# A change to a kernel

A Trainium2 kernel in Tile for eight cores. Each change is traced through the code before it is run; then its result is given, and at the end why.

## The inputs

From the reference program:

~~~python
kernel_name = 'mk_decoder_preln_d1_seqx_r2_f0b5b6'
~~~

The reference program's inputs, by name, type and shape, before any split over the cores:

~~~text
x: bfloat16 [2, 2048, 512]
ctx_1024: bfloat16 [2, 77, 512]
L0_attn_W_q: bfloat16 [512, 512]
L0_attn_W_k: bfloat16 [512, 512]
L0_attn_W_v: bfloat16 [512, 512]
L0_attn_W_o: bfloat16 [512, 512]
L0_ffn_weights: bfloat16 [512, 512]
L0_ffn_scale: bfloat16 [512]
L0_ffn_bias: bfloat16 [512]
~~~

## The kernel

This version passes the check below.

~~~python
import ml_dtypes
import numpy as np
import concourse.bass as bass
from concourse import mybir
B, S, D, H, DK, FC = 2, 2048, 512, 16, 32, 77
EPS = 1e-5
GELU_A = 0.044715
GELU_C = 1.5957691216057308
NPT = 22
def input_shard_spec():
    heads = (("core_b", "hbm"), None)
    return {
        "x": ("core_a", None, None),
        "ctx_1024": ("core_a", None, None),
        "L0_attn_W_q": heads,
        "L0_attn_W_k": heads,
        "L0_attn_W_v": heads,
    }
def _tables():
    inv = 1.0 / 10000.0 ** (np.arange(0, DK, 2, dtype=np.float32) / DK)
    ang = np.arange(S, dtype=np.float32)[None, :] * inv[:, None].astype(np.float32)
    cos = np.repeat(np.cos(ang), 2, axis=0)
    sin = np.repeat(np.sin(ang), 2, axis=0)
    sin[0::2] *= -1.0
    t = np.stack([np.tile(cos, (4, 1)), np.tile(sin, (4, 1))], axis=1)
    t = t.reshape(128, 2, 4, 512).transpose(2, 0, 1, 3)
    return np.ascontiguousarray(t).astype(np.float16)
class Clock:
    LAT = 0.2
    def __init__(self):
        self.t = {"pe": 0.0, "act": 0.0, "dve": 0.0, "pool": 0.0}
        self.mode = None
    def op(self, eng, cost, ready=0.0):
        start = max(self.t[eng], ready + self.LAT)
        self.t[eng] = start + cost
        return self.t[eng]
    def pe(self, cols, mode, ready=0.0):
        start = max(self.t["pe"] + (0.11 if mode != self.mode else 0.0), ready + self.LAT)
        self.mode = mode
        self.t["pe"] = start + cols / 1950.0
        return self.t["pe"]
def kernel(tc, ins, outs):
    nc = tc.nc
    bf, f32, f16 = mybir.dt.bfloat16, mybir.dt.float32, mybir.dt.float16
    AF, ALU, ET = mybir.ActivationFunctionType, mybir.AluOpType, mybir.EngineType
    x, ctx = ins["x"], ins["ctx_1024"]
    out = outs[0]
    group = [list(range(8))]
    ck = Clock()
    rope_d = nc.inline_tensor(_tables(), name="rope_tables")
    cst = np.zeros((128, 256), np.float32)
    cst[:, :128] = np.eye(128)
    cst[np.arange(128), 128 + (np.arange(128) ^ 1)] = 1.0
    cst_d = nc.inline_tensor(cst.astype(ml_dtypes.bfloat16), name="const_mats")
    pid_pe = nc.tensor.partition_id()
    pid_sp = nc.sync.partition_id()
    slot0 = nc.tensor.snap((pid_pe // 4) * 4)
    tok0 = nc.sync.snap((pid_sp % 4) * 128)
    with (
        tc.manual_schedule(engines={ET.PE, ET.Activation, ET.DVE, ET.Pool, ET.SP}),
        tc.sbuf_pool(name="const", bufs=1) as cp,
        tc.sbuf_pool(name="xin", bufs=2) as xp,
        tc.sbuf_pool(name="work", bufs=2) as wp,
        tc.sbuf_pool(name="once", bufs=1) as w1,
        tc.sbuf_pool(name="pt", bufs=NPT) as pp,
        tc.psum_pool(name="sps", bufs=2) as sps,
        tc.psum_pool(name="ops", bufs=1) as ops,
        tc.psum_pool(name="mps", bufs=2) as mps,
    ):
        V_, A_, G_, T_ = nc.vector, nc.scalar, nc.gpsimd, nc.tensor
        xg = [cp.tile([128, 4, 512], bf, name=f"xg{grp}") for grp in range(4)]
        rope = [cp.tile([128, 2, 512], f16, name=f"rope{grp}") for grp in range(4)]
        cmat = cp.tile([128, 256], bf, name="cmat")
        ident, pswap = cmat[:, 0:128], cmat[:, 128:256]
        for n in range(4):
            nc.sync.dma_start(out=xg[0][:, n, :], in_=x[0, n * 128 : (n + 1) * 128, :])
        wraw = {}
        A_.dma_start(out=cmat[:], in_=cst_d[:, :])
        for nm in ("q", "k", "v"):
            wraw[nm] = cp.tile([128, 512], bf, name=f"w{nm}")
            A_.dma_start(out=wraw[nm][:], in_=ins[f"L0_attn_W_{nm}"][:, :])
        A_.dma_start(out=rope[0][:], in_=rope_d[0])
        A_.preload_act_table_set("natural_log_exp_and_others")
        for grp in range(1, 4):
            nc.sync.dma_start(
                out=xg[grp][:],
                in_=x[0, grp * 512 : (grp + 1) * 512, :].rearrange("(n p) d -> p n d", p=128),
            )
            nc.sync.dma_start(out=rope[grp][:], in_=rope_d[grp])
        wo_raw = cp.tile([128, 4, 512], bf, name="wo_raw")
        nc.sync.dma_start(out=wo_raw[:], in_=ins["L0_attn_W_o"][:, :].rearrange("(n p) d -> p n d", p=128))
        wf_raw = cp.tile([128, 4, 512], bf, name="wf_raw")
        nc.sync.dma_start(out=wf_raw[:], in_=ins["L0_ffn_weights"][:, :].rearrange("(n p) d -> p n d", p=128))
        ctx_sb = cp.tile([FC, 512], bf, name="ctx_sb")
        nc.sync.dma_start(out=ctx_sb[:], in_=ctx[0, :, :])
        fscale = cp.tile([128, 4], bf, name="fscale")
        with nc.allow_non_contiguous_dma("small per-row scale"):
            nc.sync.dma_start(out=fscale[:], in_=ins["L0_ffn_scale"][:].rearrange("(n p) -> p n", p=128))
        biasb = cp.tile([128, 512], bf, name="biasb")
        nc.sync.dma_start(out=biasb[:], in_=ins["L0_ffn_bias"][:].unsqueeze(0).to_broadcast([128, 512]))
        xown = []
        for j in range(4):
            t = cp.tile([128, 512], bf, name=f"xown{j}")
            nc.sync.dma_start(out=t[:], in_=x[0, bass.ds(tok0 + j * 512, 128), :])
            xown.append(t)
        dummy = cp.tile([128, 512], bf, name="dummy")
        V_.memset(dummy[:], 0.5)
        epsc = cp.tile([128, 1], f32, name="epsc")
        V_.memset(epsc[:], EPS)
        ones = cp.tile([128, 32], bf, name="ones")
        V_.memset(ones[:], 1.0)
        neghalf = cp.tile([128, 4], f32, name="neghalf")
        G_.memset(neghalf[:], -0.5)
        masks, pads, zero1 = [], [], cp.tile([128, 1], f32, name="zero1")
        G_.memset(zero1[:], 0.0)
        for m in range(2):
            t = cp.tile([128, 1], f32, name=f"mask{m}")
            for r in range(4):
                G_.memset(t[32 * r : 32 * r + 32, :], 1.0 if r % 2 == m else 0.0)
            masks.append(t)
        for m in range(2):
            t = cp.tile([128, 1], f32, name=f"pad{m}")
            G_.memset(t[:], 0.0)
            for i in range(2):
                r = 64 * i + 32 * (1 - m)
                G_.memset(t[r : r + 1, :], 1.0)
            pads.append(t)
        def warm(n):
            w = mps.tile([128, 512], f32, name="m")
            for _ in range(n):
                T_.matmul(w[:], dummy[:, 0:128], dummy[:], start=True, stop=True)
        warm(6)
        xT = [cp.tile([128, 4, 512], bf, name=f"xT{grp}") for grp in range(4)]
        KZ = [[cp.tile([128, 512], bf, name=f"K{p}_{g}") for p in range(2)] for g in range(4)]
        QZ = [[cp.tile([128, 512], bf, name=f"Q{p}_{g}") for p in range(2)] for g in range(4)]
        V = [cp.tile([128, 4, 128], bf, name=f"V{grp}") for grp in range(4)]
        mv = [cp.tile([128, 4, 2], f32, name=f"mv{grp}") for grp in range(4)]
        nb = [cp.tile([128, 4], f32, name=f"nb{grp}") for grp in range(4)]
        rs = [cp.tile([128, 4], f32, name=f"rs{grp}") for grp in range(4)]
        def stats(grp, n):
            st = wp.tile([128, 6], f32, name="st")
            V_.bn_stats(st[:], xg[grp][:, n, :])
            V_.bn_aggr(mv[grp][:, n, :], st[:])
        def masked(eng, dst, src, m, is_k, sl=slice(0, 512)):
            eng.tensor_scalar(dst[:, sl], src, masks[m][:, 0:1], (pads[m] if is_k else zero1)[:, 0:1], ALU.mult, ALU.add)
        wT = {}
        def wtrans(nm):
            if nm == "v":
                ps = mps.tile([128, 4, 128], bf, name="m")
                for dt in range(4):
                    T_.transpose(ps[:, dt, :], wraw[nm][:, dt * 128 : (dt + 1) * 128], ident)
                t = cp.tile([128, 4, 128], bf, name="wTv")
            else:
                ps = sps.tile([128, 4, 256], f32, name="s")
                for dt in range(4):
                    T_.matmul(ps[:, dt, :], wraw[nm][:, dt * 128 : (dt + 1) * 128], cmat[:], start=True, stop=True)
                t = cp.tile([128, 4, 256], bf, name=f"wT{nm}")
            wT[nm] = t
            return ps, t
        def ln_exp(lo, hi):
            lv = wp.tile([128, 4], f32, name="lv")
            A_.activation(lv[:, lo:hi], mv[0][:, lo:hi, 1], AF.Ln, bias=epsc[:, 0:1])
            A_.activation(rs[0][:, lo:hi], lv[:, lo:hi], AF.Exp, scale=-0.5)
        xh = {}
        def normalise_x(eng, grp, n):
            t = wp.tile([128, 512], bf, name=f"xh{n % 2}")
            if eng is V_:
                V_.tensor_scalar(t[:], xg[grp][:, n, :], mv[grp][:, n, 0:1], rs[grp][:, n : n + 1], ALU.subtract, ALU.mult)
            else:
                G_.tensor_scalar(t[:], xg[grp][:, n, :], rs[grp][:, n : n + 1], nb[grp][:, n : n + 1], ALU.mult, ALU.add)
            xh[grp, n] = t
        def neg_mean_rstd(grp, lo, hi):
            G_.tensor_tensor(out=nb[grp][:, lo:hi], in0=mv[grp][:, lo:hi, 0], in1=rs[grp][:, lo:hi], op=ALU.mult)
            G_.tensor_scalar(nb[grp][:, lo:hi], nb[grp][:, lo:hi], -1.0, 0.0, ALU.mult, ALU.add)
        def xtrans(grp, n):
            ps = mps.tile([128, 4, 128], bf, name="m")
            for dt in range(4):
                T_.transpose(ps[:, dt, :], xh[grp, n][:, dt * 128 : (dt + 1) * 128], ident)
            return ps
        def evac_x(eng, ps, grp, n):
            dst = xT[grp][:, :, n * 128 : (n + 1) * 128]
            if eng is A_:
                A_.activation(dst, ps[:], AF.Copy)
            else:
                V_.tensor_copy(dst, ps[:])
        for n in range(4):
            stats(0, n)
        psq, tq = wtrans("q")
        psk, tk = wtrans("k")
        ln_exp(0, 2)
        A_.activation(tq[:], psq[:], AF.Copy)
        neg_mean_rstd(0, 1, 2)
        normalise_x(G_, 0, 1)
        normalise_x(V_, 0, 0)
        ln_exp(2, 4)
        A_.activation(tk[:], psk[:], AF.Copy)
        normalise_x(V_, 0, 2)
        normalise_x(V_, 0, 3)
        p = xtrans(0, 0)
        evac_x(V_, p, 0, 0)
        p = xtrans(0, 1)
        evac_x(V_, p, 0, 1)
        p = xtrans(0, 2)
        evac_x(A_, p, 0, 2)
        p = xtrans(0, 3)
        evac_x(V_, p, 0, 3)
        psv, tv = wtrans("v")
        A_.activation(tv[:], psv[:], AF.Copy)
        stats(1, 0)
        stats(1, 1)
        def rot0(nm, sl):
            res = []
            for half in range(2):
                t = ops.tile([128, 2, 512], f32, name="O") if nm == "k" and False else mps.tile([128, 512], f32, name="m")
                for dt in range(4):
                    T_.matmul(t[:, sl], wT[nm][:, dt, half * 128 : half * 128 + 128], xT[0][:, dt, sl], start=dt == 0, stop=dt == 3)
                r = wp.tile([128, 512], bf, name=f"t{half + 1}")
                V_.tensor_tensor(out=r[:, sl], in0=t[:, sl], in1=rope[0][:, half, sl], op=ALU.mult)
                res.append(r)
            return res
        full, k0, k1 = slice(0, 512), slice(0, 128), slice(128, 512)
        a, b = rot0("q", full)
        qf = wp.tile([128, 512], bf, name="qkf")
        V_.tensor_tensor(out=qf[:], in0=a[:], in1=b[:], op=ALU.add)
        masked(G_, QZ[0][1], qf[:], 1, False)
        A_.activation(QZ[0][0][:], qf[:], AF.Copy, scale=masks[0][:, 0:1])
        a, b = rot0("k", k0)
        kf = wp.tile([128, 512], bf, name="qkf")
        V_.tensor_tensor(out=kf[:, k0], in0=a[:, k0], in1=b[:, k0], op=ALU.add)
        masked(V_, KZ[0][0], kf[:, k0], 0, True, k0)
        masked(V_, KZ[0][1], kf[:, k0], 1, True, k0)
        a, b = rot0("k", k1)
        V_.tensor_tensor(out=kf[:, k1], in0=a[:, k1], in1=b[:, k1], op=ALU.add)
        masked(G_, KZ[0][0], kf[:, k1], 0, True, k1)
        masked(G_, KZ[0][1], kf[:, k1], 1, True, k1)
        ck.t.update(pe=0.0, act=0.0, dve=1.3, pool=2.2)
        k_ready = [2.2, 1e9, 1e9, 1e9]
        q_ready = [0.0, 1e9, 1e9, 1e9]
        v_ready = [1e9] * 4
        def rotary(nm, grp):
            p1 = mps.tile([128, 512], f32, name="m")
            for dt in range(4):
                T_.matmul(p1[:], wT[nm][:, dt, 0:128], xT[grp][:, dt, :], start=dt == 0, stop=dt == 3)
            e = ck.pe(2048, "f")
            ps = wp.tile([128, 512], bf, name="p1s")
            V_.tensor_copy(ps[:], p1[:])
            e = ck.op("dve", 0.6, e)
            t1 = wp.tile([128, 512], bf, name="t1")
            V_.tensor_tensor(out=t1[:], in0=ps[:], in1=rope[grp][:, 0, :], op=ALU.mult)
            ck.op("dve", 0.335, e)
            yield e, 512
            p2 = mps.tile([128, 512], f32, name="m")
            T_.matmul(p2[:], pswap, ps[:], start=True, stop=True)
            e = ck.pe(512, "f", e)
            t2 = wp.tile([128, 512], bf, name="t2")
            V_.tensor_tensor(out=t2[:], in0=p2[:], in1=rope[grp][:, 1, :], op=ALU.mult)
            e = ck.op("dve", 0.6, e)
            full = wp.tile([128, 512], bf, name="qkf")
            V_.tensor_tensor(out=full[:], in0=t1[:], in1=t2[:], op=ALU.add)
            e = ck.op("dve", 0.335, e)
            dst = (KZ if nm == "k" else QZ)[grp]
            for m in range(2):
                masked(G_, dst[m], full[:], m, nm == "k")
                e = ck.op("pool", 0.75, e)
            (k_ready if nm == "k" else q_ready)[grp] = e
        def v_part(grp):
            ps = mps.tile([128, 4, 128], f32, name="m")
            for n in range(4):
                if n == 2:
                    yield ck.t["pe"], 1024
                for dt in range(4):
                    T_.matmul(ps[:, n, :], xT[grp][:, dt, n * 128 : (n + 1) * 128], wT["v"][:, dt, :], start=dt == 0, stop=dt == 3)
                e = ck.pe(512, "f")
            V_.tensor_copy(V[grp][:], ps[:])
            v_ready[grp] = ck.op("dve", 0.6, e)
        def group_task(grp):
            for n in range(2 if grp == 1 else 0, 4):
                stats(grp, n)
                e = ck.op("dve", 0.68)
            ve = wp.tile([128, 4], f32, name="ve")
            G_.tensor_scalar(ve[:], mv[grp][:, :, 1], 1.0, EPS, ALU.mult, ALU.add)
            G_.tensor_tensor(out=rs[grp][:], in0=ve[:], in1=neghalf[:], op=ALU.pow)
            neg_mean_rstd(grp, 0, 4)
            e = ck.op("pool", 1.4, e)
            r = {}
            for n in range(4):
                eng = G_ if n % 2 else V_
                normalise_x(eng, grp, n)
                r[n] = ck.op("pool" if n % 2 else "dve", 0.75 if n % 2 else 0.33, e)
            for n in (0, 2, 1, 3):
                yield r[n], 512
                ps = xtrans(grp, n)
                e = ck.pe(512, "f", r[n])
                evac_x(V_, ps, grp, n)
                e = ck.op("dve", 0.335, e)
            yield e, 2048
            yield from rotary("k", grp)
            yield ck.t["pe"], 1024
            yield from v_part(grp)
        def v0_task():
            yield 0.0, 1024
            yield from v_part(0)
        def q_task(grp):
            yield 0.0, 2048
            yield from rotary("q", grp)
        late = {}
        def evac_t(dst, src, cols):
            V_.tensor_copy(dst, src)
            return ck.op("dve", 0.065 + cols * 0.52 / 1000)
        def wo_task():
            woT = cp.tile([128, 4, 512], bf, name="woT")
            for g in range(4):
                yield 0.0, 512
                ps = mps.tile([128, 4, 128], bf, name="m")
                for m in range(4):
                    T_.transpose(ps[:, m, :], wo_raw[:, m, g * 128 : (g + 1) * 128], ident)
                ck.pe(512, "f")
                evac_t(woT[:, g, :], ps[:].rearrange("p a b -> p (a b)"), 512)
            late["woT"] = woT
        def wf_task():
            sg = w1.tile([128, 4, 512], bf, name="sgn")
            fs = cp.tile([128, 4], f32, name="fs32")
            fn = cp.tile([128, 4], f32, name="fsn")
            V_.tensor_copy(fs[:], fscale[:])
            V_.tensor_scalar(fn[:], fs[:], -1.0, None, ALU.mult)
            V_.tensor_scalar(fs[:], fs[:], 2.0, None, ALU.mult)
            for n in range(4):
                V_.tensor_scalar(sg[:, n, :], wf_raw[:, n, :], 0.0, fs[:, n : n + 1], ALU.is_ge, ALU.mult)
                V_.tensor_scalar(sg[:, n, :], sg[:, n, :], fn[:, n : n + 1], None, ALU.add)
                e = ck.op("dve", 0.66)
            wfT = cp.tile([128, 4, 512], bf, name="wfT")
            for dt in range(4):
                yield e, 512
                ps = mps.tile([128, 4, 128], bf, name="m")
                for n in range(4):
                    T_.transpose(ps[:, n, :], sg[:, n, dt * 128 : (dt + 1) * 128], ident)
                ck.pe(512, "f")
                evac_t(wfT[:, dt, :], ps[:].rearrange("p a b -> p (a b)"), 512)
            late["wfT"] = wfT
        def ctx_task():
            yield 0.0, 512
            cT = cp.tile([128, 4, FC], bf, name="cT")
            ps = mps.tile([128, 4, 128], bf, name="m")
            for dt in range(4):
                T_.transpose(ps[:, dt, 0:FC], ctx_sb[:, dt * 128 : (dt + 1) * 128], ident[0:FC, 0:FC])
            ck.pe(512, "f")
            evac_t(cT[:], ps[:, :, 0:FC], 4 * FC)
            late["cT"] = cT
        def layer_norm(src, final):
            st = wp.tile([128, 6], f32, name="lst")
            V_.bn_stats(st[:], src[:])
            m = wp.tile([128, 2], f32, name="lmv")
            V_.bn_aggr(m[:], st[:])
            e = ck.op("dve", 0.68)
            r = wp.tile([128, 1], f32, name="lrs")
            if final:
                lv = wp.tile([128, 1], f32, name="llv")
                A_.activation(lv[:], m[:, 1:2], AF.Ln, bias=epsc[:, 0:1])
                A_.activation(r[:], lv[:], AF.Exp, scale=-0.5)
            else:
                ve = wp.tile([128, 1], f32, name="lve")
                G_.tensor_scalar(ve[:], m[:, 1:2], 1.0, EPS, ALU.mult, ALU.add)
                G_.tensor_tensor(out=r[:], in0=ve[:], in1=neghalf[:, 0:1], op=ALU.pow)
                e = ck.op("pool", 0.6, e)
            xn = wp.tile([128, 512], bf, name="lxn")
            V_.tensor_scalar(xn[:], src[:], m[:, 0:1], r[:, 0:1], ALU.subtract, ALU.mult)
            e = ck.op("dve", 0.33, e)
            yield e, 512
            ps = mps.tile([128, 4, 128], bf, name="m")
            for dt in range(4):
                T_.transpose(ps[:, dt, :], xn[:, dt * 128 : (dt + 1) * 128], ident)
            e = ck.pe(512, "f", e)
            xt = wp.tile([128, 4, 128], bf, name="lxt")
            V_.tensor_copy(xt[:], ps[:])
            e = ck.op("dve", 0.33, e)
            return xt, e
        def tail(j, rcv, ready, final=False):
            yield ready, 2048
            wo = mps.tile([128, 512], f32, name="m")
            for g in range(4):
                T_.matmul(wo[:], rcv[:, bass.ds(slot0 + g, 1), :], late["woT"][:, g, :], start=g == 0, stop=g == 3)
            e = ck.pe(2048, "f", ready)
            x1 = wp.tile([128, 512], bf, name="x1")
            V_.tensor_tensor(out=x1[:], in0=wo[:], in1=xown[j][:], op=ALU.add)
            ck.op("dve", 0.6, e)
            xt, e = yield from layer_norm(x1, final)
            yield e, 512
            hp = mps.tile([128, 128], f32, name="m")
            for dt in range(4):
                T_.matmul(hp[:FC, :], late["cT"][:, dt, :], xt[:, dt, :], start=dt == 0, stop=dt == 3)
            e = ck.pe(512, "f", e)
            h = wp.tile([128, 128], f32, name="h")
            V_.tensor_copy(h[:FC], hp[:FC])
            u = wp.tile([128, 128], f32, name="u")
            V_.tensor_tensor(out=u[:FC], in0=h[:FC], in1=h[:FC], op=ALU.mult)
            V_.scalar_tensor_tensor(out=u[:FC], in0=u[:FC], scalar=1.0 / GELU_A, in1=h[:FC], op0=ALU.add, op1=ALU.mult)
            e = ck.op("dve", 0.6, e)
            if not final:
                while ck.t["act"] < e and not state.get("drain"):
                    yield e, 0
            A_.activation(u[:FC], u[:FC], AF.Exp, scale=-GELU_C * GELU_A)
            e = ck.op("act", 0.2, e)
            V_.tensor_scalar(u[:FC], u[:FC], 1.0, None, ALU.add)
            V_.reciprocal(u[:FC], u[:FC])
            g = wp.tile([128, 128], bf, name="g")
            V_.tensor_tensor(out=g[:FC], in0=u[:FC], in1=h[:FC], op=ALU.mult)
            e = ck.op("dve", 1.2, e)
            yield e, 512
            op = mps.tile([128, 512], f32, name="m")
            T_.matmul(op[:], g[:FC, :], ctx_sb[:], start=True, stop=True)
            e = ck.pe(512, "f", e)
            x2 = wp.tile([128, 512], bf, name="x2")
            V_.tensor_tensor(out=x2[:], in0=op[:], in1=x1[:], op=ALU.add)
            ck.op("dve", 0.6, e)
            xt, e = yield from layer_norm(x2, final)
            yield e, 2048
            yp = mps.tile([128, 512], f32, name="m")
            for dt in range(4):
                T_.matmul(yp[:], xt[:, dt, :], late["wfT"][:, dt, :], start=dt == 0, stop=dt == 3)
            e = ck.pe(2048, "f", e)
            y = wp.tile([128, 512], bf, name="y")
            V_.tensor_tensor(out=y[:], in0=yp[:], in1=biasb[:], op=ALU.add)
            V_.tensor_scalar(y[:], y[:], 100.0, -100.0, ALU.min, ALU.max)
            yo = xp.tile([128, 512], bf, name="yo")
            V_.tensor_tensor(out=yo[:], in0=x2[:], in1=y[:], op=ALU.add)
            ck.op("dve", 1.2, e)
            ev = xp.tile([128, 8, 512], bf, name="ev")
            with tc.collective(replica_groups=group, shared_outs=[ev[:]], sems=1) as cc:
                cc.remote_dma_broadcast_einops(ev[:], yo[:], remote_sem=cc.sems[0], repeat="R p f -> S p R f")
                cc.wait_inc(cc.sems[0], 16, acquire=[ev[:]])
            for b in range(2):
                nc.sync.dma_start(
                    out=out[b, j * 512 : (j + 1) * 512, :].rearrange("(r p) f -> p r f", p=128), in_=ev[:, 4 * b : 4 * b + 4, :]
                )
        def normalise(j, o, e, final):
            r = w1.tile([128, 512], f32, name="rcp")
            snd = xp.tile([128, 8, 128], bf, name="snd")
            half = snd[:, 0:4, :].rearrange("p a b -> p (a b)")
            if not final:
                od = w1.tile([128, 2, 512], f32, name="od")
                V_.tensor_copy(od[:], o[:])
                e = ck.op("dve", 1.13, e)
                o = od
                V_.reciprocal(r[:], o[:, 1, :])
                ck.op("dve", 3.3)
            else:
                lr = w1.tile([128, 512], f32, name="lr")
                A_.activation(lr[:], o[:, 1, :], AF.Ln)
                A_.activation(r[:], lr[:], AF.Exp, scale=-1.0)
            V_.tensor_tensor(out=half, in0=o[:, 0, :], in1=r[:], op=ALU.mult)
            V_.tensor_copy(snd[:, 4:8, :], snd[:, 0:4, :])
            e = ck.op("dve", 0.95)
            rcv = xp.tile([128, 8, 128], bf, name="rcv")
            with tc.collective(replica_groups=group, shared_outs=[rcv[:]], sems=1) as cc:
                cc.remote_dma_broadcast_einops(rcv[:], snd[:], remote_sem=cc.sems[0], rearrange="R p S f -> S p R f")
                cc.wait_inc(cc.sems[0], 16, acquire=[rcv[:]])
            return rcv, e + 5.0
        tasks = [v0_task(), group_task(1), group_task(2), group_task(3), q_task(1), wo_task(), q_task(2), wf_task(), ctx_task(), q_task(3)]
        pending = {"want": None, "gen": None}
        Ptile, exp_end = {}, {}
        avq = []
        state = {"O": None, "o_free": 0.0}
        def task_head():
            while pending["want"] is None and tasks:
                g = tasks[0]
                try:
                    pending["want"] = next(g)
                except StopIteration:
                    tasks.pop(0)
            return pending["want"]
        def run_task():
            g = tasks[0]
            pending["want"] = None
            try:
                pending["want"] = next(g)
            except StopIteration:
                tasks.pop(0)
        def av_ready(j, kt):
            e = max(exp_end[j, kt, 0], exp_end[j, kt, 1], v_ready[kt // 4])
            return max(e, state["o_free"]) if kt == 0 else e
        def emit_av():
            j, kt = avq.pop(0)
            e = av_ready(j, kt)
            if kt == 0:
                state["O"] = ops.tile([128, 2, 512], f32, name="O")
            O = state["O"]
            kg, kn = kt // 4, kt % 4
            for which in range(2):
                for h in range(4):
                    lhsT = V[kg][:, kn, 32 * h : 32 * h + 32] if which == 0 else ones[:]
                    T_.matmul(
                        O[32 * h : 32 * h + 32, which, :], lhsT, Ptile[j, kt, h % 2][:, h // 2, :],
                        start=kt == 0, stop=kt == 15, tile_position=(0, 32 * h), skip_group_check=True,
                    )
                e2 = ck.pe(512, "c", e)
            if kt == 15:
                rcv, ready = normalise(j, O, e2, j == 3)
                state["o_free"] = ready - 5.0 - 0.95 - 3.3
                tasks.append(tail(j, rcv, ready, j == 3))
        def fill(limit):
            while True:
                now = ck.t["pe"]
                if now >= limit:
                    return
                h = task_head()
                if h and h[0] + ck.LAT <= now + 0.05 and now + h[1] / 1950.0 + 0.1 <= limit + 0.35:
                    run_task()
                    continue
                if avq and av_ready(*avq[0]) + ck.LAT <= now + 0.05 and now + 0.64 <= limit + 0.35:
                    emit_av()
                    continue
                nxt = [v for v in ([h[0]] if h else []) + ([av_ready(*avq[0])] if avq else []) if now < v + ck.LAT < limit]
                if not nxt:
                    return
                ck.t["pe"] = min(nxt) + ck.LAT
        hist = []
        for j in range(4):
            for kt in range(16):
                kg, kn = kt // 4, kt % 4
                for p in range(2):
                    need = max(k_ready[kg] if kt != 0 else 0.0, q_ready[j])
                    guard = 0
                    while need > ck.t["pe"] + 0.3 and guard < 400:
                        guard += 1
                        before = ck.t["pe"]
                        fill(max(before + 0.3, min(need, before + 1.0)))
                        need = max(k_ready[kg] if kt != 0 else 0.0, q_ready[j])
                        ck.t["pe"] = max(ck.t["pe"], before + 0.2)
                    s = sps.tile([128, 2, 512], f32, name="s")
                    for i in range(2):
                        r = 64 * i
                        T_.matmul(
                            s[:, i, :], KZ[kg][p][r : r + 64, kn * 128 : (kn + 1) * 128], QZ[j][p][r : r + 64, :],
                            start=True, stop=True, tile_position=(r, 0),
                        )
                    e = ck.pe(512, "r", hist[-2] if len(hist) > 1 else 0.0)
                    pt = pp.tile([128, 2, 512], bf, name="pt")
                    A_.activation(pt[:], s[:], AF.Exp, scale=DK ** -0.5)
                    e = ck.op("act", 0.904, e)
                    hist.append(e)
                    exp_end[j, kt, p] = e
                    Ptile[j, kt, p] = pt
                    if p == 1:
                        avq.append((j, kt))
                    while len(avq) > NPT // 2 - 2:
                        emit_av()
                    if j == 3 and kt == 15 and p == 1:
                        break
                    fill(hist[-2] + ck.LAT if len(hist) > 1 else ck.t["pe"])
        state["drain"] = True
        while len(avq) > 1:
            if av_ready(*avq[0]) <= ck.t["pe"] or not task_head():
                emit_av()
            else:
                run_task()
        while avq:
            emit_av()
        while task_head():
            run_task()
~~~

## The check

Each version is built for the chip and then run in the instruction-level simulator with its race detector on. The run must end, and the outputs must be finite and agree with the reference within bounds. A version can fail by a data race, a semaphore race, a deadlock, NaN or inf, wrong values, a read of memory that it has not written, or a refusal by the build. The simulator fills memory that was never written with NaN and refuses most reads of bytes that still belong to an earlier tile. Tile gives a tile its slot at its first write; tiles of one tag take their slots in the order in which the code first writes them, while other ready work may be reordered; a deadlock over slots is found when the kernel is built. The race detector takes semaphore waits and drains, with what follows from them, as order. Queue order serves between TensorE's matmuls and transposes, except in the row-tile case below; on another engine it does not order a compute instruction's write after an earlier compute instruction's read, whatever the distance. It also counts as data races, when nothing orders them, two engines on one PSUM bank and 32-partition quadrant, reads included; two matmuls from different row tiles of one tiling mode into one bank and quadrant; and two Pool instructions in which different Q7 cores both read or both write the same 16 partitions, the cores being counted from each operand's start partition. A wait on an engine's compute instruction covers its earlier compute instructions. Most reads of SBUF or PSUM bytes last written under another tensor's name are refused, padding included.

## Change 1, to the kernel above

~~~diff
--- before.py
+++ after.py
@@ -72,15 +72,18 @@
         rope = [cp.tile([128, 2, 512], f16, name=f"rope{grp}") for grp in range(4)]
         cmat = cp.tile([128, 256], bf, name="cmat")
         ident, pswap = cmat[:, 0:128], cmat[:, 128:256]
+        wraw = {nm: cp.tile([128, 512], bf, name=f"w{nm}") for nm in ("q", "k", "v")}
+        A_.preload_act_table_set("natural_log_exp_and_others")
+        def load_w(nm):
+            nc.sync.dma_start(out=wraw[nm][:], in_=ins[f"L0_attn_W_{nm}"][:, :])
         for n in range(4):
             nc.sync.dma_start(out=xg[0][:, n, :], in_=x[0, n * 128 : (n + 1) * 128, :])
-        wraw = {}
-        A_.dma_start(out=cmat[:], in_=cst_d[:, :])
-        for nm in ("q", "k", "v"):
-            wraw[nm] = cp.tile([128, 512], bf, name=f"w{nm}")
-            A_.dma_start(out=wraw[nm][:], in_=ins[f"L0_attn_W_{nm}"][:, :])
-        A_.dma_start(out=rope[0][:], in_=rope_d[0])
-        A_.preload_act_table_set("natural_log_exp_and_others")
+            if n == 0:
+                nc.sync.dma_start(out=cmat[:], in_=cst_d[:, :])
+        load_w("q")
+        load_w("k")
+        nc.sync.dma_start(out=rope[0][:], in_=rope_d[0])
+        load_w("v")
         for grp in range(1, 4):
             nc.sync.dma_start(
                 out=xg[grp][:],
@@ -125,11 +128,11 @@
                 r = 64 * i + 32 * (1 - m)
                 G_.memset(t[r : r + 1, :], 1.0)
             pads.append(t)
+        wtile = ops.tile([128, 2, 512], f32, name="O")
         def warm(n):
-            w = mps.tile([128, 512], f32, name="m")
             for _ in range(n):
-                T_.matmul(w[:], dummy[:, 0:128], dummy[:], start=True, stop=True)
-        warm(6)
+                T_.matmul(wtile[:, 0, :], dummy[:, 0:128], dummy[:], start=True, stop=True)
+        warm(8)
         xT = [cp.tile([128, 4, 512], bf, name=f"xT{grp}") for grp in range(4)]
         KZ = [[cp.tile([128, 512], bf, name=f"K{p}_{g}") for p in range(2)] for g in range(4)]
         QZ = [[cp.tile([128, 512], bf, name=f"Q{p}_{g}") for p in range(2)] for g in range(4)]
@@ -137,10 +140,12 @@
         mv = [cp.tile([128, 4, 2], f32, name=f"mv{grp}") for grp in range(4)]
         nb = [cp.tile([128, 4], f32, name=f"nb{grp}") for grp in range(4)]
         rs = [cp.tile([128, 4], f32, name=f"rs{grp}") for grp in range(4)]
-        def stats(grp, n):
-            st = wp.tile([128, 6], f32, name="st")
-            V_.bn_stats(st[:], xg[grp][:, n, :])
-            V_.bn_aggr(mv[grp][:, n, :], st[:])
+        def stats(grp, lo, hi):
+            st = wp.tile([128, 2, 6], f32, name="st")
+            for n in range(lo, hi):
+                V_.bn_stats(st[:, n - lo, :], xg[grp][:, n, :])
+            for n in range(lo, hi):
+                V_.bn_aggr(mv[grp][:, n, :], st[:, n - lo, :])
         def masked(eng, dst, src, m, is_k, sl=slice(0, 512)):
             eng.tensor_scalar(dst[:, sl], src, masks[m][:, 0:1], (pads[m] if is_k else zero1)[:, 0:1], ALU.mult, ALU.add)
         wT = {}
@@ -157,10 +162,10 @@
                 t = cp.tile([128, 4, 256], bf, name=f"wT{nm}")
             wT[nm] = t
             return ps, t
-        def ln_exp(lo, hi):
+        def ln_exp(grp, lo, hi):
             lv = wp.tile([128, 4], f32, name="lv")
-            A_.activation(lv[:, lo:hi], mv[0][:, lo:hi, 1], AF.Ln, bias=epsc[:, 0:1])
-            A_.activation(rs[0][:, lo:hi], lv[:, lo:hi], AF.Exp, scale=-0.5)
+            A_.activation(lv[:, lo:hi], mv[grp][:, lo:hi, 1], AF.Ln, bias=epsc[:, 0:1])
+            A_.activation(rs[grp][:, lo:hi], lv[:, lo:hi], AF.Exp, scale=-0.5)
         xh = {}
         def normalise_x(eng, grp, n):
             t = wp.tile([128, 512], bf, name=f"xh{n % 2}")
@@ -183,81 +188,100 @@
                 A_.activation(dst, ps[:], AF.Copy)
             else:
                 V_.tensor_copy(dst, ps[:])
-        for n in range(4):
-            stats(0, n)
+        stats(0, 0, 2)
+        stats(0, 2, 4)
         psq, tq = wtrans("q")
+        warm(2)
         psk, tk = wtrans("k")
-        ln_exp(0, 2)
-        A_.activation(tq[:], psq[:], AF.Copy)
+        warm(2)
+        ln_exp(0, 0, 2)
         neg_mean_rstd(0, 1, 2)
         normalise_x(G_, 0, 1)
         normalise_x(V_, 0, 0)
-        ln_exp(2, 4)
-        A_.activation(tk[:], psk[:], AF.Copy)
-        normalise_x(V_, 0, 2)
-        normalise_x(V_, 0, 3)
+        A_.activation(tq[:], psq[:], AF.Copy)
+        ln_exp(0, 2, 4)
+        neg_mean_rstd(0, 3, 4)
+        normalise_x(G_, 0, 3)
         p = xtrans(0, 0)
         evac_x(V_, p, 0, 0)
+        normalise_x(V_, 0, 2)
         p = xtrans(0, 1)
         evac_x(V_, p, 0, 1)
+        A_.activation(tk[:], psk[:], AF.Copy)
+        def rot0(nm, t, sl):
+            for half in range(2):
+                for dt in range(4):
+                    T_.matmul(t[:, half, sl], wT[nm][:, dt, half * 128 : half * 128 + 128], xT[0][:, dt, sl], start=dt == 0, stop=dt == 3)
+        def rope0(t, f, sl):
+            r = wp.tile([128, 2, 256], bf, name="tt")
+            V_.tensor_tensor(out=r[:], in0=t[:, :, sl], in1=rope[0][:, :, sl], op=ALU.mult)
+            V_.tensor_tensor(out=f[:, sl], in0=r[:, 0, :], in1=r[:, 1, :], op=ALU.add)
+        ha, hb = slice(0, 256), slice(256, 512)
+        qt = sps.tile([128, 2, 512], f32, name="s")
+        kt_ = sps.tile([128, 2, 512], f32, name="s")
+        qf = wp.tile([128, 512], bf, name="qkf")
+        kf = wp.tile([128, 512], bf, name="qkf")
+        warm(1)
+        rot0("q", qt, ha)
         p = xtrans(0, 2)
         evac_x(A_, p, 0, 2)
+        rope0(qt, qf, ha)
         p = xtrans(0, 3)
         evac_x(V_, p, 0, 3)
+        rot0("k", kt_, ha)
+        masked(G_, QZ[0][1], qf[:, ha], 1, False, ha)
+        A_.activation(QZ[0][0][:, ha], qf[:, ha], AF.Copy, scale=masks[0][:, 0:1])
+        rot0("q", qt, hb)
+        rope0(kt_, kf, ha)
+        masked(V_, KZ[0][0], kf[:, ha], 0, True, ha)
+        masked(V_, KZ[0][1], kf[:, ha], 1, True, ha)
+        rope0(qt, qf, hb)
+        masked(G_, QZ[0][1], qf[:, hb], 1, False, hb)
+        A_.activation(QZ[0][0][:, hb], qf[:, hb], AF.Copy, scale=masks[0][:, 0:1])
+        pk1 = mps.tile([128, 2, 256], f32, name="m")
+        for half in range(2):
+            for dt in range(4):
+                T_.matmul(pk1[:, half, :], wT["k"][:, dt, half * 128 : half * 128 + 128], xT[0][:, dt, hb], start=dt == 0, stop=dt == 3)
+        r = wp.tile([128, 2, 256], bf, name="tt")
+        V_.tensor_tensor(out=r[:], in0=pk1[:], in1=rope[0][:, :, hb], op=ALU.mult)
+        V_.tensor_tensor(out=kf[:, hb], in0=r[:, 0, :], in1=r[:, 1, :], op=ALU.add)
+        masked(G_, KZ[0][0], kf[:, hb], 0, True, hb)
+        masked(G_, KZ[0][1], kf[:, hb], 1, True, hb)
         psv, tv = wtrans("v")
-        A_.activation(tv[:], psv[:], AF.Copy)
-        stats(1, 0)
-        stats(1, 1)
-        def rot0(nm, sl):
-            res = []
-            for half in range(2):
-                t = ops.tile([128, 2, 512], f32, name="O") if nm == "k" and False else mps.tile([128, 512], f32, name="m")
-                for dt in range(4):
-                    T_.matmul(t[:, sl], wT[nm][:, dt, half * 128 : half * 128 + 128], xT[0][:, dt, sl], start=dt == 0, stop=dt == 3)
-                r = wp.tile([128, 512], bf, name=f"t{half + 1}")
-                V_.tensor_tensor(out=r[:, sl], in0=t[:, sl], in1=rope[0][:, half, sl], op=ALU.mult)
-                res.append(r)
-            return res
-        full, k0, k1 = slice(0, 512), slice(0, 128), slice(128, 512)
-        a, b = rot0("q", full)
-        qf = wp.tile([128, 512], bf, name="qkf")
-        V_.tensor_tensor(out=qf[:], in0=a[:], in1=b[:], op=ALU.add)
-        masked(G_, QZ[0][1], qf[:], 1, False)
-        A_.activation(QZ[0][0][:], qf[:], AF.Copy, scale=masks[0][:, 0:1])
-        a, b = rot0("k", k0)
-        kf = wp.tile([128, 512], bf, name="qkf")
-        V_.tensor_tensor(out=kf[:, k0], in0=a[:, k0], in1=b[:, k0], op=ALU.add)
-        masked(V_, KZ[0][0], kf[:, k0], 0, True, k0)
-        masked(V_, KZ[0][1], kf[:, k0], 1, True, k0)
-        a, b = rot0("k", k1)
-        V_.tensor_tensor(out=kf[:, k1], in0=a[:, k1], in1=b[:, k1], op=ALU.add)
-        masked(G_, KZ[0][0], kf[:, k1], 0, True, k1)
-        masked(G_, KZ[0][1], kf[:, k1], 1, True, k1)
-        ck.t.update(pe=0.0, act=0.0, dve=1.3, pool=2.2)
-        k_ready = [2.2, 1e9, 1e9, 1e9]
+        V_.tensor_copy(tv[:], psv[:])
+        stats(1, 0, 2)
+        stats(1, 2, 4)
+        ln_exp(1, 0, 4)
+        neg_mean_rstd(1, 0, 4)
+        s_ready = [1e9, 3.5, 1e9, 1e9]
+        xt_ready = [0.0, 1e9, 1e9, 1e9]
+        ck.t.update(pe=0.0, act=0.0, dve=3.3, pool=1.8)
+        k_ready = [0.0, 1e9, 1e9, 1e9]
         q_ready = [0.0, 1e9, 1e9, 1e9]
         v_ready = [1e9] * 4
         def rotary(nm, grp):
             p1 = mps.tile([128, 512], f32, name="m")
             for dt in range(4):
+                if dt == 2:
+                    yield 0.0, 1024
                 T_.matmul(p1[:], wT[nm][:, dt, 0:128], xT[grp][:, dt, :], start=dt == 0, stop=dt == 3)
-            e = ck.pe(2048, "f")
+                e = ck.pe(512, "f", xt_ready[grp])
             ps = wp.tile([128, 512], bf, name="p1s")
             V_.tensor_copy(ps[:], p1[:])
-            e = ck.op("dve", 0.6, e)
+            e = ck.op("dve", 0.65, e)
             t1 = wp.tile([128, 512], bf, name="t1")
             V_.tensor_tensor(out=t1[:], in0=ps[:], in1=rope[grp][:, 0, :], op=ALU.mult)
-            ck.op("dve", 0.335, e)
+            ck.op("dve", 0.4)
             yield e, 512
             p2 = mps.tile([128, 512], f32, name="m")
             T_.matmul(p2[:], pswap, ps[:], start=True, stop=True)
             e = ck.pe(512, "f", e)
             t2 = wp.tile([128, 512], bf, name="t2")
             V_.tensor_tensor(out=t2[:], in0=p2[:], in1=rope[grp][:, 1, :], op=ALU.mult)
-            e = ck.op("dve", 0.6, e)
+            e = ck.op("dve", 0.65, e)
             full = wp.tile([128, 512], bf, name="qkf")
             V_.tensor_tensor(out=full[:], in0=t1[:], in1=t2[:], op=ALU.add)
-            e = ck.op("dve", 0.335, e)
+            e = ck.op("dve", 0.45)
             dst = (KZ if nm == "k" else QZ)[grp]
             for m in range(2):
                 masked(G_, dst[m], full[:], m, nm == "k")
@@ -266,42 +290,49 @@
         def v_part(grp):
             ps = mps.tile([128, 4, 128], f32, name="m")
             for n in range(4):
-                if n == 2:
-                    yield ck.t["pe"], 1024
+                if n:
+                    yield 0.0, 512
                 for dt in range(4):
                     T_.matmul(ps[:, n, :], xT[grp][:, dt, n * 128 : (n + 1) * 128], wT["v"][:, dt, :], start=dt == 0, stop=dt == 3)
                 e = ck.pe(512, "f")
             V_.tensor_copy(V[grp][:], ps[:])
-            v_ready[grp] = ck.op("dve", 0.6, e)
-        def group_task(grp):
-            for n in range(2 if grp == 1 else 0, 4):
-                stats(grp, n)
-                e = ck.op("dve", 0.68)
+            v_ready[grp] = ck.op("dve", 0.65, e)
+        def group_stats(grp):
+            e = 0.0
+            for n in (0, 2):
+                stats(grp, n, n + 2)
+                e = ck.op("dve", 1.4)
             ve = wp.tile([128, 4], f32, name="ve")
             G_.tensor_scalar(ve[:], mv[grp][:, :, 1], 1.0, EPS, ALU.mult, ALU.add)
             G_.tensor_tensor(out=rs[grp][:], in0=ve[:], in1=neghalf[:], op=ALU.pow)
             neg_mean_rstd(grp, 0, 4)
-            e = ck.op("pool", 1.4, e)
+            s_ready[grp] = ck.op("pool", 1.7, e)
+        def group_task(grp):
             r = {}
+            while s_ready[grp] > 1e8:
+                yield ck.t["pe"] + 0.3, 0
             for n in range(4):
                 eng = G_ if n % 2 else V_
                 normalise_x(eng, grp, n)
-                r[n] = ck.op("pool" if n % 2 else "dve", 0.75 if n % 2 else 0.33, e)
+                r[n] = ck.op("pool" if n % 2 else "dve", 0.75 if n % 2 else 0.35, s_ready[grp])
             for n in (0, 2, 1, 3):
                 yield r[n], 512
                 ps = xtrans(grp, n)
                 e = ck.pe(512, "f", r[n])
                 evac_x(V_, ps, grp, n)
-                e = ck.op("dve", 0.335, e)
-            yield e, 2048
+                e = ck.op("dve", 0.4, e)
+            xt_ready[grp] = e
+            if grp < 3:
+                group_stats(grp + 1)
+            yield e, 1024
             yield from rotary("k", grp)
-            yield ck.t["pe"], 1024
+            yield 0.0, 512
             yield from v_part(grp)
         def v0_task():
-            yield 0.0, 1024
+            yield 0.0, 512
             yield from v_part(0)
         def q_task(grp):
-            yield 0.0, 2048
+            yield 0.0, 1024
             yield from rotary("q", grp)
         late = {}
         def evac_t(dst, src, cols):
@@ -375,11 +406,13 @@
             e = ck.op("dve", 0.33, e)
             return xt, e
         def tail(j, rcv, ready, final=False):
-            yield ready, 2048
+            yield ready, 1024
             wo = mps.tile([128, 512], f32, name="m")
             for g in range(4):
+                if g == 2:
+                    yield 0.0, 1024
                 T_.matmul(wo[:], rcv[:, bass.ds(slot0 + g, 1), :], late["woT"][:, g, :], start=g == 0, stop=g == 3)
-            e = ck.pe(2048, "f", ready)
+                e = ck.pe(512, "f", ready)
             x1 = wp.tile([128, 512], bf, name="x1")
             V_.tensor_tensor(out=x1[:], in0=wo[:], in1=xown[j][:], op=ALU.add)
             ck.op("dve", 0.6, e)
@@ -413,11 +446,13 @@
             V_.tensor_tensor(out=x2[:], in0=op[:], in1=x1[:], op=ALU.add)
             ck.op("dve", 0.6, e)
             xt, e = yield from layer_norm(x2, final)
-            yield e, 2048
+            yield e, 1024
             yp = mps.tile([128, 512], f32, name="m")
             for dt in range(4):
+                if dt == 2:
+                    yield 0.0, 1024
                 T_.matmul(yp[:], xt[:, dt, :], late["wfT"][:, dt, :], start=dt == 0, stop=dt == 3)
-            e = ck.pe(2048, "f", e)
+                e = ck.pe(512, "f", e)
             y = wp.tile([128, 512], bf, name="y")
             V_.tensor_tensor(out=y[:], in0=yp[:], in1=biasb[:], op=ALU.add)
             V_.tensor_scalar(y[:], y[:], 100.0, -100.0, ALU.min, ALU.max)
@@ -456,25 +491,22 @@
                 cc.wait_inc(cc.sems[0], 16, acquire=[rcv[:]])
             return rcv, e + 5.0
         tasks = [v0_task(), group_task(1), group_task(2), group_task(3), q_task(1), wo_task(), q_task(2), wf_task(), ctx_task(), q_task(3)]
-        pending = {"want": None, "gen": None}
         Ptile, exp_end = {}, {}
         avq = []
         state = {"O": None, "o_free": 0.0}
-        def task_head():
-            while pending["want"] is None and tasks:
-                g = tasks[0]
-                try:
-                    pending["want"] = next(g)
-                except StopIteration:
-                    tasks.pop(0)
-            return pending["want"]
-        def run_task():
-            g = tasks[0]
-            pending["want"] = None
+        active = []
+        def heads():
+            while len(active) < 2 and tasks:
+                advance([tasks.pop(0), None], new=True)
+            return active
+        def advance(a, new=False):
             try:
-                pending["want"] = next(g)
+                a[1] = next(a[0])
+                if new:
+                    active.append(a)
             except StopIteration:
-                tasks.pop(0)
+                if not new:
+                    active.remove(a)
         def av_ready(j, kt):
             e = max(exp_end[j, kt, 0], exp_end[j, kt, 1], v_ready[kt // 4])
             return max(e, state["o_free"]) if kt == 0 else e
@@ -502,14 +534,15 @@
                 now = ck.t["pe"]
                 if now >= limit:
                     return
-                h = task_head()
-                if h and h[0] + ck.LAT <= now + 0.05 and now + h[1] / 1950.0 + 0.1 <= limit + 0.35:
-                    run_task()
+                hs = heads()
+                fit = [a for a in hs if a[1][0] + ck.LAT <= now + 0.05 and now + a[1][1] / 1950.0 + 0.1 <= limit + 0.35]
+                if fit:
+                    advance(fit[0])
                     continue
                 if avq and av_ready(*avq[0]) + ck.LAT <= now + 0.05 and now + 0.64 <= limit + 0.35:
                     emit_av()
                     continue
-                nxt = [v for v in ([h[0]] if h else []) + ([av_ready(*avq[0])] if avq else []) if now < v + ck.LAT < limit]
+                nxt = [v for v in [a[1][0] for a in hs] + ([av_ready(*avq[0])] if avq else []) if now < v + ck.LAT < limit]
                 if not nxt:
                     return
                 ck.t["pe"] = min(nxt) + ck.LAT
@@ -549,11 +582,12 @@
                     fill(hist[-2] + ck.LAT if len(hist) > 1 else ck.t["pe"])
         state["drain"] = True
         while len(avq) > 1:
-            if av_ready(*avq[0]) <= ck.t["pe"] or not task_head():
+            fit = [a for a in heads() if a[1][0] <= ck.t["pe"]]
+            if fit and av_ready(*avq[0]) > ck.t["pe"]:
+                advance(fit[0])
+            else:
                 emit_av()
-            else:
-                run_task()
         while avq:
             emit_av()
-        while task_head():
-            run_task()
+        while heads():
+            advance(min(heads(), key=lambda a: a[1][0]))
~~~

### Trace

**1. The diff, hunk by hunk.**
- Loads: `cmat`, the three `wraw` tiles and `rope[0]` move from the ACT queue to SP; the table preload moves up.
- `wtile`: warm matmuls now write pool `ops`, tag `O`, 2 banks, instead of `mps`.
- `stats(grp, lo, hi)`: `st` becomes `[128,2,6]`; `ln_exp` takes a group.
- Prologue: reordered; `qt`, `kt_` use `sps` tag `s`; `pk1` uses `mps` tag `m`; new `wp` tag `tt`; Q and K in column halves 0:256 and 256:512.
- Group 1 statistics move to the prologue, with ACT Ln/Exp; `s_ready` and `xt_ready` are new.
- `rotary`, `v_part`, `tail`: yields inside accumulation groups, with an `m` tile open.
- `group_stats(grp + 1)` is run by the preceding group.
- Scheduler: up to two generators in `active`.

**2. Space.** PSUM: `sps` 2×2 + `ops` 2 + `mps` 2×1 = 8 banks, unchanged.
SBUF per partition, with 32-byte rounding: const 95104; xp 2×(1024+8192+2048+2048) = 26624; wp was 25600 and gains 2×(1024+32) = 2112, giving 27712; w1 12288; pt 22×2048 = 45056. The sum is 206784. Usable is about 208 KiB, leaving about 6,000 bytes. It fits.

**3. Loads and names.** `wraw` is filled before `load_w` runs. All moved loads are written ahead of `wtrans` and `rope0`, so each reader has a writer. `pending`, `task_head`, `run_task`, `k0` and `k1` have no remaining use.

**4. `wtile`.** Warm matmuls (8, 2, 2, 1) write bank 0 of the `O` slot from `dummy`, which is memset. Nothing reads it. The first AV tile `O` is first written by PE after the last `warm(1)`, and both use all 128 rows, so TensorE queue order serves. AV starts its groups with `start=kt == 0`, clearing the bits of each bank and quadrant.

**5. `stats`.** For (0,2): `st[:,0]`, `st[:,1]`, then `mv[0][:,0]`, `mv[0][:,1]`. For (2,4): `n - lo` is 0, 1 again, with `mv` columns 2, 3. No uncovered element is read. `ln_exp(1,0,4)` fills `rs[1]`, `neg_mean_rstd(1,0,4)` fills `nb[1]`; group 1 therefore has all its operands.

**6. Prologue slots and waits.** `s` in first-write order: `psq`, `psk`, `qt`, `kt_`. `qt` waits for ACT's copy to `tq`, `kt_` for the copy to `tk`.
Does a cycle form? ACT runs ln_exp(0,0,2), `tq`, ln_exp(0,2,4), `tk`, then `evac_x(A_, p, 0, 2)`. The last needs xtrans(0,2), behind `rot0("q", qt, ha)`, which needs `tq` and DVE evacuations 0 and 1. DVE's `normalise_x(V_, 0, 2)` between them needs only ln_exp(0,2,4), which is ahead on ACT. No edge points back.
`m`: xtrans 0, 1, 2, 3, `pk1`, `psv` each follow emitted evacuations. The two `xh0` and two `xh1` slots hold the four tiles.

**7. Two column halves in one bank.** `rot0("q", qt, hb)` writes columns 256:512 of both banks that `rope0(qt, qf, ha)` reads on DVE. Could PE write while DVE reads? That would be a bank collision even at disjoint columns, as the Trainium skill's PSUM page says. The DVE read is emitted first, `rope0(qt, qf, ha)` before `rot0("q", qt, hb)`, and Tile orders any two engines on one bank within a tensor, so PE waits.
The later `start=True` clears bits over the bank, not data, and the `ha` group is finished. In `pk1`, half 1 starts after half 0 ends: the same answer. `kt_` is read only at `ha`, the columns written.

**8. Values and operands.** `r` is `[128,2,256]`: half 0 times cos, half 1 (the swapped weights, `wT` columns 128:256) times sin; their sum is the rotary result. Each `tensor_tensor` has one PSUM input. Pool touches only SBUF, all from partition 0. `masked` receives `dst[:, sl]` with a matching 256-wide source, and the halves cover all 512 columns of QZ[0] and KZ[0].

**9. Emission order of K, Q, V.** Reads must be emitted after writes. At kt=4, `k_ready[1]` is 1e9 until group 1's rotary, so the guard loop calls `fill` with up to 1.0 of room; a 1024-column want needs 0.625 against 1.35, so tasks advance.
Group 2 yields while `s_ready[2] > 1e8`; group 1 sets it after its four transposes, and is ahead in `active`.
Forced `emit_av` at ten entries pops (0,0) after kt=9, (0,4) after kt=13. V[0]'s task is first in `fit` with want 0.0. Group 3 enters `active` only when two of v0, group 1, group 2 have ended, and kt=12 waits for `k_ready[3]`, so V[1] precedes (0,4). V[2] and V[3] have about four more key tiles each.

**10. Two generators and two `m` slots.** An open `p1`, `v_part`, `wo` or `yp` holds one slot over a yield. Does any task open a second while holding one? `p1` is copied out before `p2`; `xtrans`, `hp` and `op` are evacuated in the same step. Two tasks hold at most two.
Could the older hold slot 0 at a 1024 want that does not fit while the younger runs two short tiles? Yes. The younger's second tile needs its own first slot back. Slots come from a free pool, and the first tile's read is already emitted, so it is returned. A fixed rotation would lock, but the allocator is not one.

**11. Other shared tags.** `p1s`, `t1`, `lxt`, `x1`, `x2`, `h`, `u`, `g`: at most one live per task, two slots each. `xh`: group g+1 normalises only after group g's transposes. `rcv` for j=2 comes two query blocks of AV after tail 0 was queued, so its slot should be read by then.

**12. Late products and loops.** `woT` is requested with want 0.0, well ahead of tail 0, whose ready time adds 5.0. `cT` and `wfT` are used later still. Could `yield e, 0` spin? In the ordinary `fill`, now stays below hist[-2]+0.2, hence e below hist[-2]+0.05, and the ACT clock is already hist[-1]. Tail 0 also sits behind q3, so guard waits are over. `heads()` drains until both lists are empty.

**13. Weighing.** No certain fault remains. The riskiest new access is the reuse of `m` slots around an open accumulation, closed by free-pool slots and one open tile per generator; next is `qt`'s second half, closed by the bank-level dependency. The forecast is that the version should pass, with a slot deadlock as the leading alternative.

Verdict before the run: it passes the check (chance of passing: 75 in 100).

### Result

The version passed the check.

## Why change 1 passed

A near version read memory that it had not written, or went out of bounds:

~~~text
concourse.bass_interp.WorkerFailure: Worker process crashed during simulation: 1 (exit code 1), 2 (exit code 1), 3 (exit code 1), 4 (exit code 1), 5 (exit code 1), 6 (exit code 1), 7 (exit code 1), 8 (exit code 1)
Worker 1 raised RuntimeError: Attempt to read data for sbuf tensor K0_2_215 (id: 44) accessed memory that's uninitialized
(The other workers' errors are in this exception's `raised`, and on stderr.)
~~~

From that version to this one:

~~~diff
--- before.py
+++ after.py
@@ -310,5 +310,6 @@
         def group_task(grp):
             r = {}
-            yield s_ready[grp] - 1.0, 0
+            while s_ready[grp] > 1e8:
+                yield ck.t["pe"] + 0.3, 0
             for n in range(4):
                 eng = G_ if n % 2 else V_
~~~

The weakest place is a task that waits for a time not yet known. `s_ready` starts as `[1e9, 3.5, 1e9, 1e9]`, and `s_ready[2]` gets a real value only when group 1, after its four transposes, runs `group_stats(grp + 1)`. `heads()` keeps two tasks in `active`, so group 2 starts when `v0_task` ends. That is before group 1's transposes: `v0_task` stands first in `fit`, with a want of 0.0 and the same 512 columns.

The near version yielded `s_ready[grp] - 1.0, 0` once. `advance` stores that in `a[1]`, and nothing recomputes it: about 1e9 stays the want, which `fill` never finds due. Group 2 is parked, so group 3, which needs `group_stats(3)`, parks as well.

The loop over key tiles does not wait for ever: `guard < 400` ends it, and the score matmul is emitted anyway. At kt=8, p=0 it reads `KZ[2][0]`, named `K0_2`, before any write has been emitted. Tile can order only against writes already written, so the message names `K0_2_215` as uninitialized.

Here `while s_ready[grp] > 1e8:` with `yield ck.t["pe"] + 0.3, 0` polls: each resumption rereads `s_ready`, and group 2 goes on once group 1 has set it. The deciding rule, that a read must be emitted after its write, comes from the code and the message.

On a chip. No chip run of this version is shown, and a pass in the simulator leaves that open.

The trace in hindsight. The forecast was right. Step 9 decided it: the poll on `s_ready[2]`, set by group 1 ahead in `active`. It did not say that `guard < 400` lets the matmul through when a task stays parked, and step 13 ranked the `m` slots above this risk.

Step 8, "Each `tensor_tensor` has one PSUM input": the additions of `r[:, 0, :]` and `r[:, 1, :]` have none; in the new prologue only the multiplications by `rope` have one. The same step's "all from partition 0" holds for the changed lines only: the unchanged `G_.memset` calls on the masks and pads also start at partitions 32, 64 and 96.

Step 1 puts `v_part` among the "yields inside accumulation groups". Its yields fall between its four groups, with the `m` tile open; only `rotary` and `tail` yield inside a group.

Step 12, "so guard waits are over", does not follow: two active tasks allow tail 0 beside an unfinished q3. The step 2 sum recounts to 206784.

Step 9's "about four more key tiles" and step 11's "should be read by then" were estimates. The pass settles the slot-deadlock, spin and late-V doubts for this build.

To carry over. When a scheduler of generators gains concurrent tasks that hand readiness to each other, check whether a yielded time is recomputed after the other task sets it, and what a bounded wait emits when it gives up.
